# A change to a kernel

A Trainium2 kernel in raw Bass. Each change is traced through the code before it is run; then its result is given, and at the end why.

## The inputs

From the reference program:

~~~python
kernel_name = 'mk_decoder_preln_d1_seqx_r8_5bf762'
~~~

The reference program's inputs, by name, type and shape:

~~~text
x: float32 [32, 128, 128]
ctx_1024: float32 [32, 128, 128]
fside_Bx16xSxS2_0: float32 [32, 16, 128, 128]
fside_SxS2_0: float32 [128, 128]
mask_BxS2_bf0: bool [32, 128]
L0_attn_Wq: float32 [128, 128]
L0_attn_Wk: float32 [128, 128]
L0_attn_Wv: float32 [128, 128]
L0_attn_Wf: float32 [128, 256]
L0_attn_g_norm_w: float32 [32]
L0_attn_Wo: float32 [128, 128]
L0_xattn_Wq: float32 [128, 128]
L0_xattn_bq: float32 [128]
L0_xattn_Wk: float32 [128, 128]
L0_xattn_bk: float32 [128]
L0_xattn_Wv: float32 [128, 128]
L0_xattn_bv: float32 [128]
L0_xattn_Wo: float32 [128, 128]
L0_xattn_bo: float32 [128]
L0_ffn_wi: float32 [512, 128]
L0_ffn_bi: float32 [512]
L0_ffn_wo: float32 [128, 512]
L0_ffn_bo: float32 [128]
L0_ffn_lora_A: float32 [8, 16, 128]
L0_ffn_lora_B: float32 [8, 512, 16]
L0_ffn_gate_w: float32 [8, 128]
L0_ffn_gate_b: float32 [8]
~~~

## The kernel

This version passes the check below. Parts that the changes do not touch are left out, as marked.

~~~python
import concourse.bass as bass
from concourse import mybir
from contextlib import ExitStack
B, T, D = 32, 128, 128
GH, GK, GM = 4, 32, 64
XH, XD = 16, 8
XG = 4
NI = XH // XG
F, E, R = 512, 8, 16
FC = F // 128
PAIRS = B // 2
GROUP = 4
GROUPS = B // GROUP
# ... lines 14 to 16 left out
def need(engine, semaphore, count):
    if isinstance(count, int) and count <= 0:
        return
    engine.wait_ge(semaphore, count)
def hold(engine, semaphore, count, passed):
    if isinstance(count, int) and count <= 0:
# ... lines 23 to 25 left out
def upto(count, most):
    return min(count, most) if isinstance(count, int) else count
def decoder(nc, x, ctx_in, fside, amask, kmask, g_wq, g_wk, g_wv, g_wf, g_norm, g_wo,
# ... lines 29 to 33 left out
    with stack:
# ... lines 35 to 38 left out
        X = sb("X", [128, B, D])
        ident = sb("ident", [128, 128])
# ... lines 41 to 43 left out
        stats = sb("stats", [128, GROUP, 6])
        meanvar = sb("meanvar", [128, GROUP, 2])
        vareps = sb("vareps", [128, GROUP])
        rstd = sb("rstd", [128, GROUP])
# ... lines 48 to 61 left out
        x_wT = sb("x_wT", [128, 4, 128])
# ... lines 63 to 68 left out
        x_bias = sb("x_bias", [128, 128])
# ... lines 70 to 73 left out
        kmask_sb = sb("kmask_sb", [128, B * 128], u8)
# ... lines 75 to 85 left out
        before = sb("before", [128, E, E])
# ... lines 87 to 110 left out
        banks = stack.enter_context(nc.psum_tensor("banks", [128, 8, 512], fp32))
# ... lines 112 to 130 left out
        def bank(i):
            return banks[:, i, :]
# ... lines 133 to 135 left out
        def setup_sync(sp):
# ... lines 137 to 157 left out
            sp.dma_start(kmask_sb[:], kmask.rearrange("b s -> (b s)")[None, :].broadcast_to([128, B * 128])).then_inc(s_km, 16)
# ... lines 159 to 180 left out
        def setup_identity(pool):
            fill(pool, (minus_half, -0.5), (minus_one, -1.0), (slot_eps, GK * EPS), (eps_tile, EPS), (ident, 0.0))
            keep(pool, ident, ALU.not_equal, 0, [[-1, 128]], 1, other=1.0)
            pool.sem_inc(s_ident, 1)
        def setup_slot_masks(pool):
# ... lines 186 to 188 left out
            pool_step(pool, nc.gpsimd.tensor_scalar(tri_centred[0:T // 2, :], tri_centred[0:T // 2, :], -1.0 / GATE_DIV, None,
                                                    ALU.add))
# ... lines 191 to 203 left out
        def setup_constants(pool):
            fill(pool, (ones, 1.0), (twos, 2.0), (vp, 0.0), (head_ones, 0.0), (in_head, 1.0), (before, 1.0))
# ... lines 206 to 213 left out
        def setup_tensor_0(pe):
            pe.wait_ge(s_xw, XW)
            turn_weights((bank(6)[:, 128 * i:128 * i + 128], x_w_raw[:, i, :], ident[:]) for i in range(4))
        def setup_tensor_1(pe):
            pe.wait_ge(s_fw, FW)
            turn_weights((bank(7)[:, 128 * c:128 * c + 128], wi_raw[:, c, :], ident[:]) for c in range(FC))
            turn_weights(((bank(3)[:, 0:128], la_raw[:], ident[:]), (bank(3)[:, 128:128 + E], gw_raw[:], ident[0:E, 0:E])))
            turn_weights((bank(5)[:, 128 * c:128 * c + 128], wo_raw[:, c, :], ident[:]) for c in range(FC))
            pe.wait_ge(s_lb, 1)
            places = bank(4).rearrange("k (p c) -> k c p", c=FC)
            turn_weights((places[:, c, :], lb_raw[:, c, :], ident[:]) for c in range(FC))
        def setup_tensor_2(pe):
# ... lines 226 to 229 left out
            nc.tensor.matmul(bank(6)[:, 0:128], bv_wide[:], x_wT[:, 3, :], start=True, stop=False)
# ... lines 231 to 234 left out
        def setup_vector_0(dve):
# ... lines 236 to 243 left out
            nc.vector.tensor_copy(x_wT[:].rearrange("p i d -> p (i d)"), bank(6)).then_inc(s_wcopy, 1)
# ... lines 245 to 249 left out
        def setup_vector_1(dve):
# ... lines 251 to 260 left out
            nc.vector.tensor_reduce(k_mask[:], in_head[:].rearrange("p (i j) -> p j i", j=XG), AX.X, ALU.add)
            nc.vector.tensor_scalar(g_wo_sb[:], g_wo_raw[:], g_norm_col[:], float(GK) ** 0.5, ALU.mult,
                                    ALU.mult).then_inc(s_dconst, 1)
        def setup_vector_2(dve):
            dve.wait_ge(s_wT, 6)
            nc.vector.tensor_copy(x_bias[:], bank(6)[:, 0:128])
            nc.vector.tensor_copy(f_bias[:], bank(6)[:, 128:256]).then_inc(s_wcopy, 1)
        xn = carve([128, 2, 128])
# ... lines 269 to 293 left out
        G = {n: sem("g_" + n) for n in (
            "stats", "aggr", "vareps", "rstd", "lower", "neg", "xn", "xTp", "xT", "z", "abs", "exp1", "ln", "ls", "sig", "dec",
            "silu", "qbd", "csum", "eminus", "s", "sTp", "sT", "a", "am", "l", "vp", "v",
# ... lines 297 to 302 left out
        def gsa_tensor(pe, t, par, gate, turn, intra, mix, finish, ahead):
            def x_turned():
                need(pe, G["xn"], t + 1)
                need(pe, G["sT"], t - 1)
                need(pe, G["rt"], t - 3)
                for b in range(2):
                    last = nc.tensor.transpose(bank(2)[:, 128 * b:128 * b + 128], xn[:, b, :], ident[:])
# ... lines 310 to 326 left out
            def values():
                p, q = t - 1, 1 - par
                need(pe, G["s"], p + 1)
                for b in range(2):
                    last = nc.tensor.matmul(bank(3)[:, 128 * b:128 * b + 128], xT[:, q, b, :], g_wv_sb[:], start=True, stop=True)
                last.then_inc(G["vp"], 1)
            def s_turned():
# ... lines 334 to 337 left out
                for b in range(2):
                    for c in range(2):
                        i = 2 * b + c
                        last = nc.tensor.transpose(bank(2)[:, 128 * i:128 * i + 128], sp_[:, q, b, 128 * c:128 * c + 128], ident[:])
# ... lines 342 to 360 left out
            def weights_turned():
                p = t - 3
                need(pe, G["pp"], p + 1)
                need(pe, G["bm"], p)
                for b in range(2):
                    for c in range(2):
                        i = 2 * b + c
                        last = nc.tensor.transpose(bank(7)[:, 128 * i:128 * i + 128], pp[:, b, 128 * c:128 * c + 128], ident[:])
                last.then_inc(G["ppTp"], 1)
# ... lines 370 to 381 left out
            def outputs():
                p, q = t - 3, 1 - par
                need(pe, G["bm"], p + 1)
                need(pe, G["v"], p + 1)
                for b in range(2):
                    for h in range(GH):
                        last = nc.tensor.matmul(bank(6)[GK * h:GK * h + GK, 128 * b:128 * b + 128], vS[:, q, b, GK * h:GK * h + GK],
                                                Bm[:, 4 * (h % 2) + 2 * b + h // 2, :], start=True, stop=True)
                last.then_inc(G["o"], 1)
# ... lines 391 to 402 left out
            if mix:
                weights_turned()
            if finish:
# ... lines 406 to 416 left out
            if turn:
                values()
            if mix:
                outputs()
            if turn:
                s_turned()
            if finish:
                project_out()
        def gsa_normalise(act, p):
            need(act, G["neg"], p + 1)
            need(act, G["xTp"], p)
            for b in range(2):
                last = nc.scalar.activation(xn[:, b, :], X[:, 2 * p + b, :] if isinstance(p, int) else
                                            X[:, bass.ds(2 * p + b, 1), :].rearrange("p a d -> p (a d)"),
                                            ACT.Identity, bias=neg_mean[:, b:b + 1], scale=rstd[:, b:b + 1])
            last.then_inc(G["xn"], 1)
        def gsa_scalar(act, t, par, gate, turn, intra, mix, finish, ahead):
            def x_turned():
                need(act, G["xTp"], t + 1)
                need(act, G["vp"], t - 1)
# ... lines 437 to 441 left out
            def exps():
                need(act, G["abs"], t + 1)
                nc.scalar.activation(wk[:], wk[:], ACT.Exp, scale=-1.0).then_inc(G["exp1"], 1)
            def logs():
                need(act, G["exp1"], t + 1)
                nc.scalar.activation(wk[:], wk[:], ACT.Ln, bias=1.0).then_inc(G["ln"], 1)
# ... lines 448 to 473 left out
            def weights_turned():
                p, q = t - 3, 1 - par
                need(act, G["ppTp"], p + 1)
                need(act, G["b"], p - 1)
                nc.scalar.copy(ppT[:, q, :, :, :].rearrange("p b c t -> p (b c t)"), bank(7)).then_inc(G["ppT"], 1)
            def outputs():
                p, q = t - 3, 1 - par
                need(act, G["o"], p + 1)
                need(act, G["onT"], p - 1)
                nc.scalar.copy(un[:, q, :], bank(6)[:, 0:256]).then_inc(G["un"], 1)
# ... lines 484 to 495 left out
            if mix:
                weights_turned()
            if finish:
# ... lines 499 to 501 left out
            if finish:
# ... lines 503 to 511 left out
            if gate:
                absolutes()
                exps()
                logs()
            if mix:
                outputs()
            if turn:
                s_turned()
        def gsa_stats(dve, p):
            need(dve, G["aggr"], 2 * p)
            for b in range(2):
                nc.vector.bn_stats(stats[:, b, :], X[:, 2 * p + b, :]).then_inc(G["stats"], 1)
            need(dve, G["neg"], p)
            hold(dve, G["stats"], 2 * p + 2, s_passed)
            for b in range(2):
                nc.vector.bn_aggr(meanvar[:, b, :], stats[:, b, :]).then_inc(G["aggr"], 1)
        def gsa_vector(dve, t, par, gate, turn, intra, mix, finish, ahead):
            def log_sigmoid():
                p = t
                need(dve, G["ln"], p + 1)
# ... lines 532 to 569 left out
            def slot_sums():
# ... lines 571 to 573 left out
                nc.vector.tensor_reduce(rs[:], lg[:], AX.X, ALU.add).then_inc(G["sum"], 1)
# ... lines 575 to 585 left out
            def values():
                p, q = t - 1, 1 - par
                need(dve, G["vp"], p + 1)
                need(dve, G["o"], p - 1)
                nc.vector.tensor_copy(vS[:, q, :, :], bank(3)[:, 0:256].rearrange("p (b v) -> p b v", b=2)).then_inc(G["v"], 1)
            def add_to_stream():
                p = t - 4
                need(dve, G["y"], p + 1)
                x1 = X[:, bass.ds(2 * p, 2), :]
                nc.vector.tensor_tensor(x1, bank(3)[:, 0:256].rearrange("p (b d) -> p b d", b=2), x1, ALU.add).then_inc(G["x1"], 1)
# ... lines 596 to 612 left out
            if turn:
                values()
            if intra:
                slot_sums_inverted()
            if finish:
                add_to_stream()
            if gate:
                log_sigmoid()
        def gsa_rstd(pool, p):
            need(pool, G["aggr"], 2 * (p + 1))
            need(pool, G["rstd"], p)
            need(pool, G["neg"], p)
            nc.gpsimd.tensor_tensor(lower[:, 0:2], meanvar[:, 0:2, 0], minus_one[:, 0:2], ALU.mult).then_inc(G["lower"], 1)
            nc.gpsimd.tensor_tensor(vareps[:, 0:2], meanvar[:, 0:2, 1], eps_tile[:, 0:2], ALU.add).then_inc(G["vareps"], 1)
            need(pool, G["lower"], p + 1)
            need(pool, G["vareps"], p + 1)
            need(pool, G["xn"], p)
            nc.gpsimd.tensor_tensor(rstd[:, 0:2], vareps[:, 0:2], minus_half[:, 0:2], ALU.pow).then_inc(G["rstd"], 1)
            need(pool, G["rstd"], p + 1)
            nc.gpsimd.tensor_tensor(neg_mean[:, 0:2], lower[:, 0:2], rstd[:, 0:2], ALU.mult).then_inc(G["neg"], 1)
        def gsa_pool(pool, t, par, gate, turn, intra, mix, finish, ahead):
            def heads_apart():
# ... lines 635 to 637 left out
                queries = qkT[:, q, 0, :, :][:, :, None, :].broadcast_to([128, 2, 2, 128])
                heads = head_mask[:, None, :, None].broadcast_to([128, 2, 2, 128])
                nc.gpsimd.tensor_tensor(qbd[:, q, :, :, :], queries, heads, ALU.mult).then_inc(G["qbd"], 1)
# ... lines 641 to 666 left out
            if finish:
# ... lines 668 to 676 left out
        def gsa_peeled(tick, t):
            tick(t, t % 2, *(0 <= t - k < PAIRS for k in (0, 1, 2, 3, 4, -1)))
        def gsa_loop(engine, tick):
            with engine.Fori(6, PAIRS - 2, 2) as t:
                tick(t, 0, True, True, True, True, True, True)
                tick(t + 1, 1, True, True, True, True, True, True)
        ctxb = sb("c_ctx", [128, 2, 128])
        fs = sb("c_fside", [128, 2, XH, 128])
        fm = sb("c_bias", [128, 2, XH, 128])
        cm = sb("c_cm", [128, 128])
        xn2 = sb("c_xn", [128, 128])
        xcT = sb("c_xcT", [128, 2, 2, 128])
        qx = sb("c_q", [128, 2, 128])
        kx = sb("c_k", [128, 128])
        VPAD = XG * (32 + XD)
        vp = sb("c_vpad", [128, 2, NI * VPAD])
        mn = sb("c_min", [128, 2, XH])
        head_ones = sb("c_ones", [128, VPAD])
        at[0] = late
        kbd = carve([128, 2, XG, 128])
        PTs = carve([128, 2, NI, 512])
        log_den = carve([128, 128])
# ... lines 699 to 706 stand in the diff
        def x_tensor(pe, m, q, norm, project, scores, attend, finish, parts=(0, 1)):
            n = 2 * m + q
            o = 1 - q
            def all_scores():
                need(pe, C["q"], n + 2)
                need(pe, C["kbd"], n + 2)
                need(pe, C["tt"], 4 * n + 4)
                for i in range(NI):
                    rows = slice(32 * i, 32 * i + 32)
                    nc.tensor.matmul(bank(SCORE_BANKS[i]), qx[rows, o, :], kbd[rows, o, :, :].rearrange("p j s -> p (j s)"),
                                     start=True, stop=True).then_inc(C["sc"], 1)
# ... lines 718 to 724 stand in the diff
            def queries_keys():
                need(pe, C["T"], n + 3)
# ... lines 727 to 744 stand in the diff
                    need(pe, C["ptA"], n)
                else:
                    need(pe, C["ptD"], 3 * n + max(0, i - 1))
                for j in range(XG):
                    last = nc.tensor.transpose(bank(2 + i % 2)[:, 128 * j:128 * j + 128], P[:, q, XG * i + j, :], ident[:])
                last.then_inc(C["pt"], 1)
            def mix_values():
# ... lines 752 to 758 stand in the diff
                            block = vp[:, o, VPAD * i + 32 * j:VPAD * i + 32 * j + 32] if w == 0 else head_ones[:, 32 * j:32 * j + 32]
                            last = nc.tensor.matmul(bank(7)[32 * i:32 * i + 32, 128 * w:128 * w + 128], block,
                                                    PTs[:, o, i, 128 * j:128 * j + 128], start=(j == 0), stop=(j == XG - 1))
                last.then_inc(C["pv"], 1)
# ... lines 763 to 785 stand in the diff
            def exps(batch, par, i):
                need(act, C["tt"], 4 * batch + i + 1)
                for h in range(XG * i, XG * i + XG):
                    last = nc.scalar.activation(P[:, par, h, :], P[:, par, h, :], ACT.Exp, bias=mn[:, par, h:h + 1], scale=-1.0)
# ... lines 790 to 808 stand in the diff
            def weights_turned():
# ... lines 810 to 831 stand in the diff
            n = 2 * m + q + k
            return X[:, n, :] if isinstance(n, int) else X[:, bass.ds(n, 1), :].rearrange("p a d -> p (a d)")
        def x_vector(dve, m, q, norm, project, scores, attend, finish, parts=(0, 1)):
            n = 2 * m + q
            o = 1 - q
            def score(i):
                need(dve, C["fm"], n + 2)
                need(dve, C["pt"], 4 * n - 3 + i)
                hold(dve, C["sc"], 4 * n + i + 5, s_passed)
                for j in range(XG):
                    h = XG * i + j
                    last = nc.vector.tensor_tensor_reduce(out=P[:, o, h, :], in0=bank(SCORE_BANKS[i])[:, 128 * j:128 * j + 128],
                                                          in1=fm[:, o, h, :], scale=-2.0, scalar=3.0e38, op0=ALU.add,
                                                          op1=ALU.min, accum_out=mn[:, o, h:h + 1])
                last.then_inc(C["tt"], 1)
            def statistics():
                need(dve, C["xn"], n + 3)
                need(dve, C["aggr"], n + 3)
                nc.vector.bn_stats(stats[:, 0, :], x_row(m, q, 3)).then_inc(C["stats"], 1)
            def aggregates():
                need(dve, C["vareps"], n + 3)
                hold(dve, C["stats"], n + 4, s_passed)
                nc.vector.bn_aggr(meanvar[:, 0, :], stats[:, 0, :]).then_inc(C["aggr"], 1)
            def normalise():
                need(dve, C["rstd"], n + 4)
                need(dve, C["Tp"], n + 3)
                nc.vector.tensor_scalar(xn2[:], x_row(m, q, 3), meanvar[:, 0, 0:1], rstd[:, 0:1],
                                        ALU.subtract, ALU.mult).then_inc(C["xn"], 1)
            def masks():
                need(dve, C["fm"], n + 2)
                km = kmask_sb[:, bass.ds((n + 2) * T, T)]
                nc.vector.scalar_tensor_tensor(cm[:], km, -3.0e38, half_mask[:], ALU.mult, ALU.add).then_inc(C["cm"], 1)
# ... lines 864 to 881 stand in the diff
            if 0 in parts:
                if project:
# ... lines 884 to 890 stand in the diff
                    weights_turned(0)
            if 1 in parts:
                if scores:
                    score(1)
                if attend:
# ... lines 896 to 918 stand in the diff
                nc.gpsimd.tensor_tensor(vareps[:, 0:1], meanvar[:, 0, 1:2], eps_tile[:, 0:1], ALU.add).then_inc(C["vareps"], 1)
                need(pool, C["vareps"], n + 4)
                need(pool, C["xn"], n + 3)
                nc.gpsimd.tensor_tensor(rstd[:, 0:1], vareps[:, 0:1], minus_half[:, 0:1], ALU.pow).then_inc(C["rstd"], 1)
            def biases():
                need(pool, C["cm"], n + 3)
                need(pool, s_fs[q], 32 * (m + 2))
                need(pool, C["tt"], 4 * n + 4)
                nc.gpsimd.tensor_tensor(fm[:, q, :, :], fs[:, q, :, :], bc(cm[:], XH), ALU.add).then_inc(C["fm"], 1)
            def keys_apart():
                need(pool, C["k"], n + 3)
# ... lines 930 to 936 stand in the diff
                roots()
        def x_peeled(step, n, parts=(0, 1)):
            step(n // 2, n % 2, *(0 <= n + k < B for k in (3, 2, 1, 0, -1)), parts)
        def x_loop(engine, step):
            with engine.Fori(1, B // 2 - 2, 1) as m:
                step(m, 0, True, True, True, True, True)
                step(m, 1, True, True, True, True, True)
        def x_loads(sp):
            def load(m, q):
                n = 2 * m + q
                need(sp, C["Tp"], n - 1)
                sp.dma_start(ctxb[:, q, :], ctx_in[bass.ds(n, 1)].rearrange("o s d -> (o s) d")).then_inc(s_ctx[q], 16)
                need(sp, C["fm"], n - 1)
# ... lines 950 to 955 left out
            with sp.Fori(1, B // 2, 1) as m:
# ... lines 957 to 964 left out
        ex = carve([128, GROUP, E])
# ... lines 966 to 974 left out
        r1 = carve([128, FC, NT])
        hT = carve([128, FC, NT])
        us = carve([128, 2, NT]).bitcast(fp32r)
        y3 = carve([128, 2, GROUP, 128])
        gated_bias = carve([128, GROUP, 128])
        assert at[0] <= late
        M = {n: sem("f_" + n) for n in (
            "stats", "aggr", "vareps", "rstd", "xn", "Tp", "xT", "lg", "up", "uT", "l0", "mx", "sh", "ex", "fl", "gt", "eq",
            "eq2", "sum", "rank", "top", "et", "num", "den", "rden", "vs", "hot1", "hot", "hp", "um", "i1", "r1", "i2", "h",
# ... lines 984 to 990 stand in the diff
                need(pe, M["uT"], t)
                for b in range(GROUP):
                    last = nc.tensor.transpose(bank(1)[:, 128 * b:128 * b + 128], xn3[:, b, :], ident[:])
                last.then_inc(M["Tp"], 1)
            def logits():
                need(pe, M["xT"], t + 1)
                need(pe, M["l0"], t)
                for b in range(GROUP):
                    last = nc.tensor.matmul(bank(4)[:, E * b:E * b + E], xT3[:, q, 128 * b:128 * b + 128], gwT[:],
# ... lines 1000 to 1004 left out
            def choices_turned():
                need(pe, M["hot"], t + 1)
                need(pe, M["um"], t)
                for w in range(2):
                    for b in range(GROUP):
                        last = nc.tensor.transpose(bank(5 + w)[:, 128 * b:128 * b + 128], hot[:, w, b, :], ident[:])
# ... lines 1011 to 1035 left out
            if route and 0 in parts:
                x_turned()
            if expert:
                first(0)
            if route and 1 in parts:
                logits()
            if expert:
                second(0)
                first(1)
            if route and 1 in parts:
                lora_inner()
            if expert:
                second(1)
                first(2)
                first(3)
                second(2)
                second(3)
            if route and 2 in parts:
# ... lines 1054 to 1060 stand in the diff
                need(act, M["i1"], FC * p + c + 1)
                need(act, M["h"], FC * (p - 1) + c + 1)
                nc.scalar.activation(r1[:, c, :], bank(2 + c % 2), ACT.Relu, bias=bi_col[:, c:c + 1]).then_inc(M["r1"], 1)
            def x_turned():
                need(act, M["Tp"], t + 1)
                need(act, M["x_low"], t - 1)
                nc.scalar.copy(xT3[:, q, :], bank(1)).then_inc(M["xT"], 1)
            def x_high():
                need(act, M["xT"], t + 1)
                need(act, M["i1"], FC * (t - 1))
                nc.scalar.copy(xs[:, q, HIGH, :], xT3[:, q, :]).then_inc(M["x_high"], 1)
            def lora_inner():
                need(act, M["up"], t + 1)
                need(act, M["u_low"], t)
                nc.scalar.copy(uT[:], bank(1)).then_inc(M["uT"], 1)
                need(act, M["uT"], t + 1)
                need(act, M["um"], t)
                nc.scalar.copy(us[:, HIGH, :], uT[:]).then_inc(M["u_high"], 1)
            def gate_exps():
                need(act, M["sh"], t + 1)
                need(act, M["den"], t)
                nc.scalar.activation(ex[:], lgt[:], ACT.Exp).then_inc(M["ex"], 1)
            if route and 0 in parts:
                x_turned()
            if expert:
                relu(0)
            if route and 1 in parts:
                gate_exps()
            if expert:
                relu(1)
            if route and 1 in parts:
                lora_inner()
                x_high()
# ... lines 1094 to 1100 stand in the diff
                g = t + k
                return X[:, GROUP * g:GROUP * g + GROUP, :] if isinstance(g, int) else X[:, bass.ds(GROUP * g, GROUP), :]
            def step(ins, name):
                ins.then_inc(M[name], 1)
                need(dve, M[name], t + 1)
            def statistics():
                need(dve, M["aggr"], GROUP * (t + 1))
                src = x3(1)
                for b in range(GROUP):
                    nc.vector.bn_stats(stats[:, b, :], src[:, b, :]).then_inc(M["stats"], 1)
                need(dve, M["vareps"], t + 1)
                hold(dve, M["stats"], GROUP * (t + 2), s_passed)
                for b in range(GROUP):
                    nc.vector.bn_aggr(meanvar[:, b, :], stats[:, b, :]).then_inc(M["aggr"], 1)
            def normalise():
                need(dve, M["rstd"], t + 2)
                need(dve, M["Tp"], t + 1)
                src = x3(1)
                for b in range(GROUP):
                    last = nc.vector.tensor_scalar(xn3[:, b, :], src[:, b, :], meanvar[:, b, 0:1], rstd[:, b:b + 1],
                                                   ALU.subtract, ALU.mult)
                last.then_inc(M["xn"], 1)
            def logits():
                need(dve, M["lg"], t + 1)
                step(nc.vector.tensor_tensor(lgt[:], bank(4)[:, 0:GROUP * E].rearrange("p (b e) -> p b e", e=E),
                                             bc(gb_sb[:], GROUP), ALU.add), "l0")
                step(nc.vector.tensor_reduce(rmx[:], lgt[:], AX.X, ALU.max), "mx")
                step(nc.vector.tensor_tensor(lgt[:], lgt[:], inner(rmx[:], E), ALU.subtract), "sh")
            def ranks():
                need(dve, M["ex"], t + 1)
# ... lines 1131 to 1139 left out
                step(nc.vector.tensor_tensor(beats[:], beats[:], ties[:], ALU.add), "sum")
                step(nc.vector.tensor_reduce(rank[:], beats[:].rearrange("p b e j -> p (b e) j"), AX.X, ALU.add), "rank")
            def choices():
                need(dve, M["rank"], t + 1)
                need(dve, M["hp"], t)
                wide = inner(rank[:], R)
                h0 = hot[:, 0, :, :].rearrange("p b (e r) -> p (b e) r", r=R)
                h1 = hot[:, 1, :, :].rearrange("p b (e r) -> p (b e) r", r=R)
                step(nc.vector.tensor_scalar(h0, wide, 0.0, None, ALU.is_equal), "hot1")
                nc.vector.scalar_tensor_tensor(h1, wide, 1.0, h0, ALU.is_equal, ALU.subtract).then_inc(M["hot"], 1)
            def gates():
                step(nc.vector.tensor_scalar(top[:], rank[:], 2.0, None, ALU.is_lt), "top")
                step(nc.vector.tensor_tensor(top[:], top[:], ex[:].rearrange("p b e -> p (b e)"), ALU.mult), "et")
                nc.vector.tensor_reduce(num[:], top[:].rearrange("p (b e) -> p b e", e=E), AX.X, ALU.add).then_inc(M["num"], 1)
                step(nc.vector.tensor_reduce(den[:], ex[:], AX.X, ALU.add), "den")
# ... lines 1155 to 1167 left out
            def hidden(c):
                need(dve, M["i2"], FC * p + c + 1)
                need(dve, M["y"], p)
                nc.vector.scalar_tensor_tensor(hT[:, c, :], bank(2 + c % 2), neg_bi[:, c:c + 1], r1[:, c, :],
                                               ALU.max, ALU.add).then_inc(M["h"], 1)
            def add_to_stream():
                old = x3(-1)
                need(dve, M["y"], p + 1)
                need(dve, M["added"], p + 1)
                need(dve, s_out[o], 16 * (m + q))
                for b in range(GROUP):
                    last = nc.vector.scalar_tensor_tensor(y3[:, o, b, :], bank(7)[:, 128 * b:128 * b + 128], vs[:, o, b:b + 1],
                                                          old[:, b, :], ALU.mult, ALU.add)
                last.then_inc(M["out"], 1)
            if norm and 0 in parts:
                statistics()
            if route and 1 in parts:
                logits()
            if expert:
                hidden(0)
            if route and 1 in parts:
# ... lines 1189 to 1207 stand in the diff
                need(pool, M["rstd"], t + 1)
                nc.gpsimd.tensor_tensor(vareps[:], meanvar[:, :, 1], eps_tile[:, 0:GROUP], ALU.add).then_inc(M["vareps"], 1)
                need(pool, M["vareps"], t + 2)
                need(pool, M["xn"], t + 1)
                nc.gpsimd.tensor_tensor(rstd[:], vareps[:], minus_half[:, 0:GROUP], ALU.pow).then_inc(M["rstd"], 1)
            def x_low():
                need(pool, M["x_high"], t + 1)
                nc.gpsimd.tensor_tensor(xs[:, q, LOW, :], xT3[:, q, :], xs[:, q, HIGH, :], ALU.subtract).then_inc(M["x_low"], 1)
            def u_low():
                need(pool, M["u_high"], t + 1)
                nc.gpsimd.tensor_tensor(us[:, LOW, :], uT[:], us[:, HIGH, :], ALU.subtract).then_inc(M["u_low"], 1)
            def output_bias():
                need(pool, M["vs"], t + 1)
                need(pool, M["added"], t)
                nc.gpsimd.tensor_tensor(gated_bias[:], bc(f_bias[:], GROUP), inner(vs[:, q, :], 128), ALU.mult).then_inc(M["bias"], 1)
                need(pool, M["bias"], t + 1)
                x3 = X[:, bass.ds(GROUP * t, GROUP), :]
                nc.gpsimd.tensor_tensor(x3, x3, gated_bias[:], ALU.add).then_inc(M["added"], 1)
            if route and 1 in parts:
                x_low()
            if norm and 0 in parts:
                roots()
# ... lines 1230 to 1236 stand in the diff
                tick(m, 0, True, True, True)
                tick(m, 1, True, True, True)
        def f_stores(sp):
            for q in range(2):
                sp.sem_inc(s_out[q], 16)
            with sp.Fori(0, GROUPS // 2, 1) as m:
                for q in range(2):
                    g = 2 * m + q
                    sp.wait_ge(M["out"], g + 1)
                    sp.dma_start(out_d[:, bass.ds(GROUP * g, GROUP), :], y3[:, q, :, :]).then_inc(s_out[q], 16)
# ... lines 1247 to 1255 left out
        def _(pool):
            gsa = lambda *a: gsa_pool(pool, *a)
            cross = lambda *a: x_pool(pool, *a)
            experts = lambda *a: f_pool(pool, *a)
# ... lines 1260 to 1270 left out
            pool.wait_ge(G["xn"], PAIRS)
# ... lines 1272 to 1280 left out
            for n in range(0, 2):
                x_peeled(cross, n)
            x_loop(pool, cross)
            for n in range(B - 4, B - 2):
                x_peeled(cross, n)
            pool.wait_ge(C["xn"], B)
            f_peeled(experts, -1)
            x_peeled(cross, B - 2)
            f_peeled(experts, 0, (0,))
# ... lines 1290 to 1296 stand in the diff
            for t in range(GROUPS - 2, GROUPS + 1):
                f_peeled(experts, t)
        @blk.scalar
        def _(act):
            gsa = lambda *a: gsa_scalar(act, *a)
            cross = lambda *a: x_scalar(act, *a)
            experts = lambda *a: f_scalar(act, *a)
            setup_loads(act)
            nc.scalar.preload_act_table_set("natural_log_exp_and_others")
# ... lines 1306 to 1322 left out
            for n in range(0, 2):
                x_peeled(cross, n)
            x_loop(act, cross)
            for n in range(B - 4, B - 2):
                x_peeled(cross, n)
            act.wait_ge(s_small, SMALL)
            act.wait_ge(G["x1"], PAIRS)
            f_peeled(experts, -1)
            x_peeled(cross, B - 2)
            f_peeled(experts, 0, (0,))
# ... lines 1333 to 1339 stand in the diff
            for t in range(GROUPS - 2, GROUPS + 1):
                f_peeled(experts, t)
        @blk.vector
        def _(dve):
            gsa = lambda *a: gsa_vector(dve, *a)
            cross = lambda *a: x_vector(dve, *a)
            experts = lambda *a: f_vector(dve, *a)
            dve.wait_ge(s_x[0], 16)
            gsa_stats(dve, 0)
# ... lines 1349 to 1368 left out
            dve.wait_ge(G["xn"], PAIRS)
# ... lines 1370 to 1379 left out
                x_peeled(cross, n)
            x_loop(dve, cross)
            for n in range(B - 4, B - 2):
                x_peeled(cross, n)
            dve.wait_ge(C["xn"], B)
            dve.wait_ge(C["x2"], 2 * GROUP)
            f_peeled(experts, -1)
            x_peeled(cross, B - 2)
            f_peeled(experts, 0, (0,))
# ... lines 1389 to 1394 stand in the diff
            f_peeled(experts, 1)
            f_loop(dve, experts)
            for t in range(GROUPS - 2, GROUPS + 1):
                f_peeled(experts, t)
        @blk.tensor
        def _(pe):
            gsa = lambda *a: gsa_tensor(pe, *a)
            cross = lambda *a: x_tensor(pe, *a)
            experts = lambda *a: f_tensor(pe, *a)
# ... lines 1404 to 1434 left out
            for n in range(B - 4, B - 2):
                x_peeled(cross, n)
            f_peeled(experts, -1)
            x_peeled(cross, B - 2)
            pe.wait_ge(C["tt"], 4 * B)
            f_peeled(experts, 0, (0,))
            x_peeled(cross, B - 1, (0,))
            f_peeled(experts, 0, (1,))
            x_peeled(cross, B - 1, (1,))
            f_peeled(experts, 0, (2,))
            x_peeled(cross, B)
            pe.wait_ge(C["x2"], B)
            f_peeled(experts, 1)
            f_loop(pe, experts)
            for t in range(GROUPS - 2, GROUPS + 1):
                f_peeled(experts, t)
# ... lines 1451 to 1454 left out
def kernel(**inputs):
# ... lines 1456 to 1465 left out
    out = nc.dram_tensor("out_dram", (B, T, D), _mybir.dt.float32, kind="ExternalOutput").ap()
# ... lines 1467 to 1469 left out
~~~

## The check

Each version is built for the chip and then run in the instruction-level simulator with its race detector on. The run must end, and the outputs must be finite and agree with the reference within bounds. A version can fail by a data race, a semaphore race, a deadlock, NaN or inf, wrong values, a read of memory that it has not written, or a refusal by the build. The simulator fills memory that was never written with NaN and refuses most reads of bytes that still belong to an earlier tile.

## Change 1, to the kernel above

~~~diff
--- before.py
+++ after.py
@@ -699,8 +699,8 @@
         inv_den = carve([128, 128])
         oTs = carve([128, 128])
         C = {n: sem("c_" + n) for n in (
-            "stats", "aggr", "vareps", "rstd", "xn", "xbias", "Tp", "T", "qkp", "q", "k", "kbd", "cm", "fm",
-            "sc", "tt", "ex", "ln", "rc", "pt", "ptD", "ptA", "pv", "oT", "yv", "v", "x2")}
+            "stats", "aggr", "vareps", "rstd", "xn", "Tp", "T", "qkp", "q", "k", "kbd", "cm", "fm",
+            "sc", "tt", "ex", "ln", "rc", "pt", "ptD", "ptA", "pv", "oT", "vp", "yp", "v", "x2")}
         s_ctx = [sem(f"c_ctx_loaded{i}") for i in range(2)]
         s_fs = [sem(f"c_fside_loaded{i}") for i in range(2)]
         SCORE_BANKS = (1, 4, 5, 6)
@@ -718,7 +718,6 @@
             def inputs_turned():
                 need(pe, C["xn"], n + 3)
                 need(pe, s_ctx[q], 16 * (m + 2))
-                need(pe, C["x2"], n - 1)
                 need(pe, C["v"], n + 1)
                 nc.tensor.transpose(bank(0)[:, 0:128], xn2[:], ident[:])
                 nc.tensor.transpose(bank(0)[:, 128:256], ctxb[:, q, :], ident[:]).then_inc(C["Tp"], 1)
@@ -727,18 +726,13 @@
                 for w in range(2):
                     last = nc.tensor.matmul(bank(0)[:, 128 * w:128 * w + 128], x_wT[:, w, :], xcT[:, q, w, :], start=True, stop=True)
                 last.then_inc(C["qkp"], 1)
-            def outputs_values():
-                if project:
-                    need(pe, C["k"], n + 3)
-                else:
-                    need(pe, C["x2"], n - 1)
-                    need(pe, C["v"], min(n + 1, B))
-                if finish:
-                    need(pe, C["oT"], n)
-                    last = nc.tensor.matmul(bank(0)[:, 0:128], oTs[:], x_wT[:, 3, :], start=True, stop=True)
-                if scores:
-                    last = nc.tensor.matmul(bank(0)[:, 128:256], xcT[:, o, 1, :], x_wT[:, 2, :], start=True, stop=True)
-                last.then_inc(C["yv"], 1)
+            def values():
+                need(pe, C["k"], min(n + 3, B) if isinstance(n, int) else n + 3)
+                nc.tensor.matmul(bank(0)[:, 128:256], xcT[:, o, 1, :], x_wT[:, 2, :], start=True, stop=True).then_inc(C["vp"], 1)
+            def outputs():
+                need(pe, C["oT"], n)
+                nc.tensor.matmul(bank(7)[:, 256:384], ident[:], x_bias[:], start=True, stop=False)
+                nc.tensor.matmul(bank(7)[:, 256:384], oTs[:], x_wT[:, 3, :], start=False, stop=True).then_inc(C["yp"], 1)
             def weights_turned(i):
                 need(pe, C["ex"], 4 * n + i + 1)
                 if i == 1:
@@ -752,7 +746,7 @@
                 need(pe, C["ptD"], 3 * n)
                 need(pe, C["ptA"], n)
                 need(pe, C["v"], n)
-                need(pe, C["oT"], n - 1)
+                need(pe, C["x2"], n - 1)
                 for w in range(2):
                     for j in range(XG):
                         for i in range(NI):
@@ -763,23 +757,24 @@
             if 0 in parts:
                 if scores:
                     all_scores()
+                if attend:
+                    weights_turned(0)
                 if project:
                     inputs_turned()
-                if attend:
-                    weights_turned(0)
             if 1 in parts:
                 if attend:
                     weights_turned(1)
+                if finish:
+                    mix_values()
                 if project:
                     queries_keys()
-                if finish:
-                    mix_values()
                 if attend:
                     weights_turned(2)
-                if scores or finish:
-                    outputs_values()
-                if attend:
                     weights_turned(3)
+                if scores:
+                    values()
+                if finish:
+                    outputs()
         def x_scalar(act, m, q, norm, project, scores, attend, finish, parts=(0, 1)):
             n = 2 * m + q
             o = 1 - q
@@ -790,19 +785,22 @@
                 last.then_inc(C["ex"], 1)
             def inputs_turned():
                 need(act, C["Tp"], n + 3)
-                need(act, C["yv"], n + 1)
+                need(act, C["vp"], n + 1)
                 nc.scalar.copy(xcT[:, q, :, :].rearrange("p w t -> p (w t)"), bank(0)[:, 0:256]).then_inc(C["T"], 1)
-            def queries_keys():
+            def queries():
                 need(act, C["qkp"], n + 3)
                 need(act, C["sc"], 4 * n + 4)
                 nc.scalar.activation(qx[:, q, :], bank(0)[:, 0:128], ACT.Identity, bias=bq_col[:],
                                      scale=0.5 * float(XD) ** -0.5).then_inc(C["q"], 1)
+            def keys():
+                need(act, C["qkp"], n + 3)
                 need(act, C["kbd"], n + 2)
                 nc.scalar.activation(kx[:], bank(0)[:, 128:256], ACT.Identity, bias=bk_col[:]).then_inc(C["k"], 1)
-            def denominators():
+            def denominator_logs():
                 need(act, C["pv"], n)
                 need(act, C["rc"], n - 1)
                 nc.scalar.activation(log_den[:], bank(7)[:, 128:256], ACT.Ln).then_inc(C["ln"], 1)
+            def denominators_inverted():
                 need(act, C["ln"], n)
                 need(act, C["oT"], n - 1)
                 nc.scalar.activation(inv_den[:], log_den[:], ACT.Exp, scale=-1.0).then_inc(C["rc"], 1)
@@ -810,22 +808,25 @@
                 need(act, C["pt"], 4 * n + 4)
                 need(act, C["pv"], n - 1)
                 nc.scalar.copy(PTs[:, q, 3, :], bank(3)).then_inc(C["ptA"], 1)
-            if 0 in parts:
-                if attend:
-                    exps(n, q, 1)
-                if project:
-                    inputs_turned()
+            if attend and 0 in parts:
+                exps(n, q, 1)
             if 1 in parts:
                 if attend:
                     exps(n, q, 2)
                 if project:
-                    queries_keys()
-                if finish:
-                    denominators()
+                    inputs_turned()
                 if attend:
                     exps(n, q, 3)
                 if scores:
                     exps(n + 1, o, 0)
+                if finish:
+                    denominator_logs()
+                if project:
+                    keys()
+                if finish:
+                    denominators_inverted()
+                if project:
+                    queries()
                 if attend:
                     weights_turned()
         def x_row(m, q, k):
@@ -864,18 +865,17 @@
             def outputs():
                 need(dve, C["pv"], n)
                 need(dve, C["rc"], n)
-                need(dve, C["yv"], n + 1)
+                need(dve, C["yp"], n - 1)
                 nc.vector.tensor_tensor(oTs[:], bank(7)[:, 0:128], inv_den[:], ALU.mult).then_inc(C["oT"], 1)
             def weights_turned(i):
                 need(dve, C["pt"], 4 * n + i + 1)
                 need(dve, C["pv"], n - 1)
                 nc.vector.tensor_copy(PTs[:, q, i, :], bank(2 + i % 2)).then_inc(C["ptD"], 1)
             def add_to_stream():
-                need(dve, C["yv"], n + 2)
-                need(dve, C["xbias"], n)
-                nc.vector.tensor_tensor(x_row(m, q, -1), bank(0)[:, 0:128], x_row(m, q, -1), ALU.add).then_inc(C["x2"], 1)
+                need(dve, C["yp"], n)
+                nc.vector.tensor_tensor(x_row(m, q, -1), bank(7)[:, 256:384], x_row(m, q, -1), ALU.add).then_inc(C["x2"], 1)
             def values():
-                need(dve, C["yv"], n + 2)
+                need(dve, C["vp"], n + 2)
                 need(dve, C["pv"], n)
                 dst = vp[:, o, :].rearrange("p (i j w) -> p i j w", i=NI, j=XG)[:, :, :, 0:XD]
                 nc.vector.tensor_copy(dst, bank(0)[:, 128:256].rearrange("p (i j d) -> p i j d", i=NI, j=XG)).then_inc(C["v"], 1)
@@ -884,7 +884,6 @@
                     masks()
                 if norm:
                     statistics()
-                    aggregates()
                 if scores:
                     score(0)
                 if attend:
@@ -896,23 +895,22 @@
                     weights_turned(1)
                 if scores:
                     score(2)
+                if norm:
+                    aggregates()
+                if scores:
+                    score(3)
                 if finish:
                     outputs()
-                if scores:
-                    score(3)
                 if attend:
                     weights_turned(2)
+                if finish:
+                    add_to_stream()
                 if scores:
                     values()
-                if finish:
-                    add_to_stream()
                 if norm:
                     normalise()
         def x_pool(pool, m, q, norm, project, scores, attend, finish, parts=(0, 1)):
             n = 2 * m + q
-            def output_bias():
-                need(pool, C["xn"], n + 3)
-                nc.gpsimd.tensor_tensor(x_row(m, q, 2), x_row(m, q, 2), x_bias[:], ALU.add).then_inc(C["xbias"], 1)
             def roots():
                 need(pool, C["aggr"], n + 4)
                 need(pool, C["rstd"], n + 3)
@@ -930,7 +928,6 @@
                 need(pool, C["sc"], 4 * n + 4)
                 nc.gpsimd.tensor_tensor(kbd[:, q, :, :], bc(kx[:], XG), inner(k_mask[:], 128), ALU.mult).then_inc(C["kbd"], 1)
             if project:
-                output_bias()
                 biases()
                 keys_apart()
             if norm:
@@ -984,7 +981,7 @@
             "y", "out", "bias", "added",
             "x_high", "x_low", "u_high", "u_low")}
         s_out = [sem(f"stored{i}") for i in range(2)]
-        def f_tensor(pe, m, q, norm, route, expert, parts=(0, 1, 2)):
+        def f_tensor(pe, m, q, norm, route, expert, parts=(0, 1, 2, 3)):
             t = 2 * m + q
             def x_turned():
                 need(pe, M["xn"], t + 1)
@@ -1054,7 +1051,7 @@
                 choices_turned()
             if expert:
                 down()
-        def f_scalar(act, m, q, norm, route, expert, parts=(0, 1, 2)):
+        def f_scalar(act, m, q, norm, route, expert, parts=(0, 1, 2, 3)):
             t = 2 * m + q
             p = t - 1
             def relu(c):
@@ -1094,7 +1091,7 @@
             if expert:
                 relu(2)
                 relu(3)
-        def f_vector(dve, m, q, norm, route, expert, parts=(0, 1, 2)):
+        def f_vector(dve, m, q, norm, route, expert, parts=(0, 1, 2, 3)):
             t = 2 * m + q
             p, o = t - 1, 1 - q
             def x3(k):
@@ -1189,19 +1186,20 @@
                 ranks()
             if expert:
                 hidden(1)
+            if route and 1 in parts:
+                choices()
             if route and 2 in parts:
-                choices()
                 gates()
             if expert:
                 hidden(2)
                 hidden(3)
             if route and 2 in parts:
                 chosen_inner()
-            if norm and 2 in parts:
+            if norm and 3 in parts:
                 normalise()
             if expert:
                 add_to_stream()
-        def f_pool(pool, m, q, norm, route, expert, parts=(0, 1, 2)):
+        def f_pool(pool, m, q, norm, route, expert, parts=(0, 1, 2, 3)):
             t = 2 * m + q
             def roots():
                 need(pool, M["aggr"], GROUP * (t + 2))
@@ -1230,7 +1228,7 @@
             if route and 2 in parts:
                 u_low()
                 output_bias()
-        def f_peeled(tick, t, parts=(0, 1, 2)):
+        def f_peeled(tick, t, parts=(0, 1, 2, 3)):
             tick(t // 2, t % 2, *(0 <= t + k < GROUPS for k in (1, 0, -1)), parts)
         def f_loop(engine, tick):
             with engine.Fori(1, GROUPS // 2 - 1, 1) as m:
@@ -1290,7 +1288,7 @@
             x_peeled(cross, B - 1, (0,))
             f_peeled(experts, 0, (1,))
             x_peeled(cross, B - 1, (1,))
-            f_peeled(experts, 0, (2,))
+            f_peeled(experts, 0, (2, 3))
             x_peeled(cross, B)
             f_peeled(experts, 1)
             f_loop(pool, experts)
@@ -1333,7 +1331,7 @@
             x_peeled(cross, B - 1, (0,))
             f_peeled(experts, 0, (1,))
             x_peeled(cross, B - 1, (1,))
-            f_peeled(experts, 0, (2,))
+            f_peeled(experts, 0, (2, 3))
             x_peeled(cross, B)
             f_peeled(experts, 1)
             f_loop(act, experts)
@@ -1389,6 +1387,7 @@
             x_peeled(cross, B - 1, (0,))
             f_peeled(experts, 0, (1,))
             x_peeled(cross, B - 1, (1,))
+            f_peeled(experts, 0, (3,))
             f_peeled(experts, 0, (2,))
             x_peeled(cross, B)
             dve.wait_ge(C["x2"], B)
~~~

### Trace

1. Hunks in order.
 - Semaphores: `xbias` and `yv` go; `vp` and `yp` come.
 - PE `inputs_turned` loses its `x2` wait (bank 0).
 - PE `outputs_values` splits into `values` (bank 0, columns 128:256, `vp`) and `outputs` (bank 7, columns 256:384, bias by an identity matmul, `yp`).
 - PE `mix_values` waits `x2` instead of `oT`; the PE order changes.
 - ACT: `inputs_turned` waits `vp`; `queries_keys` splits into `queries` and `keys`; the denominators split in two; the order changes.
 - DVE: `outputs`, `add_to_stream` and `values` wait on the new names; `aggregates`, `score(3)` and `add_to_stream` move.
 - Pool: `output_bias` goes.
 - Experts: a part 3 holds `normalise`; `choices` moves to part 1; the peeled calls change.

2. Names and counts. At step n, PE `values` serves batch n+1, so `vp` reaches n+2, which DVE `values` waits for. PE `outputs` serves batch n-1, so `yp` reaches n, matching `need(dve, C["yp"], n)`. At n = 30 `project` is false and `min(n + 3, B)` gives 32, the final value of `k`. In the loop n+3 is at most 30. Counts close.

3. Bank 7. Can `outputs` overwrite while ACT or DVE still reads it? PE waits `need(pe, C["oT"], n)`. DVE's `oT` increment follows its read of columns 0:128, and that instruction waits `rc` n, which follows the ACT Ln read of columns 128:256 through `need(act, C["ln"], n)`. All bank 7 reads are finished. The next `mix_values`, at step n+1, waits `x2` n, the completed add that reads columns 256:384. Step n = 10: `oT` 10, then `yp` 10, then `x2` 10; step 11 waits `x2` 10. This closes.

4. Accumulation in bank 7. The Trainium skill's PSUM page says a `first_mm` clears bits over the whole bank × quadrants. The `mix_values` groups all precede the identity matmul on PE and are complete by then. The second matmul uses `start=False` on the same columns and adds to `x_bias`. The identity product gives `x_bias` itself, so the sum equals the old bias plus projection. `x_bias` is written by `setup_vector_2` on DVE, long before the DVE `oT` increment that PE waits for. Operands are SBUF fp32 and the output is in PSUM, which is legal. The values stay right.

5. `oTs` reuse. DVE `outputs` at step n waits `yp` n-1, the previous read of `oTs`. Closed. `xcT[:, q]` is last read by PE `values` of step n-1, giving `vp` n+1, exactly the ACT wait in `inputs_turned`. Closed.

6. Bank 0, data overwrite. PE `inputs_turned` at step n rewrites columns 0:256. The previous readers are DVE `values` (waited as `v` n+1) and ACT `queries` of step n-1. For the latter, `all_scores` earlier in the same part waits `need(pe, C["q"], n + 2)`, which is that step's `queries`. So those bytes are safe. The ACT copy into `xcT` is complete before `queries_keys` writes, because that waits `T` n+3.

7. Bank 0, later in the step. PE now has `weights_turned(3)`, then `values()`, whose only own wait is
`need(pe, C["k"], min(n + 3, B) if isinstance(n, int) else n + 3)`.
It writes `bank(0)[:, 128:256]`. ACT now runs `keys()`, `denominators_inverted()`, `queries()`. `k` n+3 is incremented by `keys`, and only afterwards does ACT read `bank(0)[:, 0:128]` in `queries`. Formerly the order within `queries_keys` was the `q` activation, then the `k` activation. The Trainium skill states that ScalarE is strict FIFO, so `k` covered both reads of the bank. Now it covers only one.

8. Does some other edge order `queries` of step n before PE `values` of step n? Take n = 10.
 - PE waits before `values`: from step 9 or earlier `q` 12, `kbd` 12, `tt` 44, `xn` 13, `v` 10 and 11, `x2` 9, `ptA` 10, `ptD` 30 and the load in `s_ctx`; then `ex` 41 to 44, `ptD` 31 and 32, `T` 13, `k` 13.
 - `ex` 44 comes from `exps(n, q, 3)`, ahead of `keys` on ACT. `T` 13 comes from ACT `inputs_turned`, also ahead. `ptD` 32 comes from DVE `weights_turned(1)`, before DVE meets `rc`.
 - The increment for `queries` is `q` 13, first awaited by `all_scores` of step 11.
 So nothing orders them. `queries` itself waits only `qkp` 13 and `sc` 44, both already met, so nothing holds it until after `values` either.

9. First trip. At n = -1, `project` and `scores` are true and `finish` is false. ACT then runs `keys` followed directly by `queries`. Once `k` reaches 2, PE is free to start the value matmul into bank 0 just as ACT starts reading bank 0 for `qx`. Both use all 128 partitions. The columns are disjoint, but the Trainium skill's PSUM page says that a TensorE write and a ScalarE read of one bank × quadrant collide even at disjoint columns, and that the hardware does not arbitrate. Exclusion is therefore required by bank, and none exists here.

10. A second pair on the same bank: DVE `values` waits `vp` n+2 and `pv` n, then reads bank 0 columns 128:256. Neither wait covers ACT `queries` by itself. At n = -1 `pv` imposes nothing, so ScalarE and VectorE can read bank 0 together. Later steps with `finish` run `add_to_stream` first, which waits `yp` n and so `rc` n; `rc` precedes `queries` on ACT, so that still does not order it.

11. Deadlock. DVE `outputs` needs `rc`; ACT reaches it after `exps(n + 1, o, 0)`, which needs `tt` 4n+5 from DVE `score(0)`, earlier on DVE. `keys` needs `qkp` n+3 from PE `queries_keys`, which needs `T` from ACT `inputs_turned`, earlier on ACT. PE `outputs` needs `oT` n, and DVE `add_to_stream` then needs `yp` n. DVE `weights_turned(2)`, before it, needs `pt` 4n+3 from PE `weights_turned(2)`, earlier on PE. Pool `roots` needs `aggr` n+4, which DVE supplies before `outputs`, and DVE `normalise` comes last. No cycle.

12. Statistics. `statistics` waits `aggr` n+3 before rewriting `stats`; `aggregates` still waits `vareps` n+3 and holds on `stats` n+4. `meanvar` is also read by the previous `normalise`, which `statistics` waits for as `xn` n+3, ahead of `aggregates` on DVE. Moving `aggregates` closes.

13. Expert parts. DVE's early part 3 for t = 0 waits `rstd` 2 and `Tp` 1, which come from pool and PE part 0. `choices` in part 1 waits `rank` 1 and writes `hot`, read by PE only in part 2 after `hot` 1. The full default tuple includes 3, and the other engines have no part 3 work. These close.

14. Removed `output_bias`. Its write of X and its waiter `need(dve, C["xbias"], n)` go together; the bias now enters through bank 7. No stale wait remains in the printed lines.

15. Ranking. The data values and counts close, and no hang appears. The one open fault is bank 0: PE `values` released by `k` while ACT `queries` still has to read that bank. It is unordered in every step that has both `project` and `scores`, first at n = -1. The forecast is a PSUM bank conflict reported as a data race; the remaining doubt is whether the check tests whole banks or only bytes.

Verdict before the run: it fails with a data race (chance of passing: 20 in 100).

### Result

The version failed with a data race.

~~~text
PsumBankConflict: PSUM bank conflict (core 0): PE WRITE(banks) and the earlier Activation READ(banks) both use PSUM bank 0, partitions 0-31, and nothing orders them: the earlier instruction is Activation instruction #273 and engine PE is only synchronized with Activation instructions through #272.
Prior Instruction I-1261 : ACT Activation wait:S[c_qkp]>=2 out=[dt.float32@c_q_set+128:[[256, 128], [1, 128]]] in=[dt.float32@banks_set:[[4096, 128], [1, 128]], dt.float32@bq_col_set:[[1, 128], [1, 1]], 0.1767766952966369, 0] func=ActivationFunctionType.Identity  update:S[c_q]++1
Current Instruction I-4308 :  PE Matmult wait:S[c_k]>=2 out=[dt.float32@banks_set+128:[[4096, 128], [1, 128]]] in=[dt.float32@x_wT_set+256:[[512, 128], [1, 128]], dt.float32@c_xcT_set+128:[[512, 128], [1, 128]]] start_tensor_calc=True stop_tensor_calc=True tile_size=(128, 128) tile_position=(0, 0)  update:S[c_vp]++1
~~~

## Trying a fix

Step 9 of the trace found this fault: at n = -1 Activation instruction #273 is `queries` (`c_q`), reading bank 0 columns 0:128. The PE Matmult is `values`, released by `c_k` >= 2, hence synchronized only through `keys`, #272. It must wait for `q`.

~~~diff
--- before.py
+++ after.py
@@ -728,5 +728,5 @@
                 last.then_inc(C["qkp"], 1)
             def values():
-                need(pe, C["k"], min(n + 3, B) if isinstance(n, int) else n + 3)
+                need(pe, C["q"], min(n + 3, B) if isinstance(n, int) else n + 3)
                 nc.tensor.matmul(bank(0)[:, 128:256], xcT[:, o, 1, :], x_wT[:, 2, :], start=True, stop=True).then_inc(C["vp"], 1)
             def outputs():
~~~

`q` n+3 is incremented last, so it covers both ACT reads of bank 0, and DVE `values` inherits that through `vp`. Counts match `k`, ending at 32. `queries` needs `qkp` n+3, `sc` 4n+4 and, ahead of it on ACT, `pv` n and `tt` 4n+5, none dependent on PE `values` of this step, so no cycle appears. A second fault hidden in left-out lines remains the main risk. Chance of passing: 88 in 100.

The patched version passed the check.

The pass confirms that the wait on `q` orders PE `values` after both ACT reads of bank 0; the patched version was not run on a chip. It cures the fault and gives up some overlap: for one, PE `values` can no longer run beside `denominators_inverted`, which does not touch bank 0. The overlap of `values` with `queries` was the fault itself. At n = 30 `q` already stands at 32, awaited by `all_scores`, so the wait adds nothing there. No other printed place needs the same mending.

## Why change 1 failed

Between two engines, PSUM is kept apart by bank and 32-partition quadrant, not by column: the check's message and the PSUM page named in step 9 both go by that. Before the change the `q` activation came first and the `k` activation second on ScalarE's in-order queue, so one wait on `k` covered both reads of bank 0.

A chip can be harmed too: the same page says such an overlap is not arbitrated, raises `PSUM_COLLISION` and mostly gives the reader wrong data.

The trace in hindsight. Steps 7 to 9 decided it, and they hold: the new order on ACT takes the `queries` read out of what `k` covers, first at n = -1.

In step 2, `project` tests n + 2 < 32, so it is false at n = 30; the loop's m ends at 13, its last n is 27, and n+3 is at most 30.

The result settles step 15's doubt: the check goes by bank and partitions, since columns 0:128 and 128:256 conflict. Step 10's second pair, ACT and DVE on bank 0, is in the failing version as well; the patched version orders it through `q`, then `vp`.

To carry over. When one engine's instructions are split or reordered, check each wait on one instruction's semaphore that also covered accesses of the instructions ahead of it, and judge two engines' PSUM accesses by bank and quadrant, not by columns.
